# A change to a kernel

A Trainium2 kernel in raw Bass. Each change is traced through the code before it is run; then its result is given, and at the end why.

## The inputs

From the reference program:

~~~python
kernel_name = 'mk_flamingo_gated_d1_seqx_r4_4a5adc'
~~~

The reference program's inputs, by name, type and shape:

~~~text
x: float32 [32, 128, 1024]
ctx_4096: float32 [32, 128, 1024]
g_xattn: float32 [1]
g_ffn: float32 [1]
L0_xattn_Wq: float32 [1024, 1024]
L0_xattn_bq: float32 [1024]
L0_xattn_Wk: float32 [1024, 256]
L0_xattn_bk: float32 [256]
L0_xattn_Wv: float32 [1024, 256]
L0_xattn_bv: float32 [256]
L0_xattn_Wo: float32 [1024, 1024]
L0_xattn_bo: float32 [1024]
L0_ffn_weight: float32 [1024, 1024]
L0_ffn_bias: float32 [1024]
L0_ffn_lora_A: float32 [3, 16, 1024]
L0_ffn_lora_B: float32 [3, 1024, 16]
L0_ffn_lora_start_indices: int32 [4]
~~~

## The kernel

This version passes the check below. Parts that the changes do not touch are left out, as marked.

~~~python
from contextlib import ExitStack
import concourse.bass as bass
from concourse import mybir
F32 = mybir.dt.float32
F32R = mybir.dt.float32r
I32 = mybir.dt.int32
ALU = mybir.AluOpType
ACT = mybir.ActivationFunctionType
AX_X = mybir.AxisListType.X
P = 128
BATCHES = 32
PAIRS = BATCHES // 2
EMBED = 1024
KC = EMBED // P
NUM_KV = 8
GROUPS = 4
DH = 32
KVD = NUM_KV * DH
HALF = EMBED // 2
UNITS = 8
SCALE = float(DH) ** -0.5
EPS = 1e-5
ADAPTERS = 3
RANK = 16
LR = ADAPTERS * RANK
LO_ROW = 64
STACK = LO_ROW + LR
DMA = 16
HOMES = 188 * 1024
TERMS = 3
GROUP_MM = KC * TERMS
PAIR_GROUPS = 12
FIRST_Q = 4
Q_STACK_TERMS = (0, 0, 1)
K_STACK_TERMS = (0, 1, 0)
S_ROWS = 3 * DH
class Step:
    def __init__(self, offset, loop=0, per=1):
        self.n = loop * per + offset
        self.offset, self.loop, self.per = offset, loop, per
    def __add__(self, k):
        return Step(self.offset + k, self.loop, self.per)
    def const(self):
        return isinstance(self.n, int)
    def within(self, count):
        return not self.const() or 0 <= self.n < count
    def at(self, n):
        return self.const() and self.n == n
    def slot(self, k):
        return self.n % k if self.const() else self.offset % k
    def uses(self, k):
        return self.n // k if self.const() else self.loop * (self.per // k) + self.offset // k
def need(engine, semaphore, count):
    if not isinstance(count, int) or count > 0:
        engine.wait_ge(semaphore, count)
def unit_of(a, s):
    return (a, s) if s >= 0 else (a + (-1), s + UNITS)
def flat(t):
    return t.rearrange("p a b -> p (a b)") if len(t.shape) == 3 else t.rearrange("p a b c -> p (a b c)")
def wide_k(t):
    return t.rearrange("p (k n) -> p k n", k=2)
class Memory:
    def __init__(self, nc, ctx):
        def sb(name, shape, dt=F32):
            return ctx.enter_context(nc.sbuf_tensor(name, shape, dt))
        def sem(name):
            return ctx.enter_context(nc.semaphore(name))
        def pair(name, shape, dt=F32):
            return [sb(f"{name}{i}", shape, dt) for i in range(2)]
        def hi_lo(name, shape):
            return [sb(f"{name}_{t}", shape, F32R) for t in ("hi", "lo")]
        self.sem = sem
        start, size = nc.bump_sbuf(HOMES)
        def home(name, shape, dt, offset):
            assert 0 <= offset < size - start
            return nc.alloc_sbuf_tensor_at(name, shape, dt, offset=start + offset)
        KB = 1024
# ... lines 78 to 92 left out
        self.probs = [home(f"probs{i}", [P, GROUPS, P], F32, 2 * i * KB) for i in range(4)]
        self.probsT = [home(f"probsT{i}", [P, GROUPS, P], F32, (8 + 2 * i) * KB) for i in range(4)]
# ... lines 95 to 99 left out
        self.x_nat = [home(f"x_nat{i}", [P, EMBED], F32, (32 + 4 * i) * KB) for i in range(2)]
        self.atT = [home(f"atT_{t}", [P, KC, P], F32R, (32 + 4 * i) * KB) for i, t in enumerate(("hi", "lo"))]
        self.x2T = [x2T_even, self.atT]
        self.k_stack = [home(f"k_stack{i}", [P, 4, 2, P], F32R, (40 + 4 * i) * KB) for i in range(2)]
        self.k_out = [home(f"k_out_{t}", [P, 2, 2, P], F32R, (44 + 2 * i) * KB) for i, t in enumerate(("hi", "lo"))]
        self.raw_x = [home(f"raw_x{i}", [P, EMBED], F32, (48 + 4 * i) * KB) for i in range(2)]
        self.x1 = [home(f"x1_{i}", [P, EMBED], F32, (40 + 4 * i) * KB) for i in range(4)]
        self.bo_row = home("bo_row", [P, EMBED], F32, 56 * KB)
        self.x2_row = home("x2_row", [P, EMBED], F32, 56 * KB)
        self.q_ring = [[sb(f"q_ring{i}_{t}", [P, 2, 2, P], F32R) for t in ("hi", "lo")] for i in range(2)]
        self.v_out = sb("v_out", [P, 2, KVD])
        self.moments = pair("moments", [P, P, 2])
        self.values = pair("values", [P, KVD])
        self.la = sb("la", [P, KC, LR])
        self.uT = sb("uT", [STACK, P], F32R)
        self.u_odd = sb("u_odd", [LR, P])
        self.bq_col = sb("bq_col", [P, KC])
        self.bk_col = sb("bk_col", [P, 2])
        self.bv_row = sb("bv_row", [P, KVD])
        self.gates = sb("gates", [P, 2])
        self.tanhs = sb("tanhs", [P, 2])
        self.mask = sb("mask", [P, BATCHES])
        self.row_f = sb("row_f", [P, 1])
        self.ident = sb("ident", [P, P])
        self.minus_half = sb("minus_half", [P, 1])
        self.row_max, self.neg_max, self.row_sum, self.inv_sum = (
            sb(n, [P, UNITS, GROUPS]) for n in ("row_max", "neg_max", "row_sum", "inv_sum"))
        self.stats = pair("stats", [P, 2, 6])
        self.mean_var = pair("mean_var", [P, 2])
        self.var_eps = pair("var_eps", [P, 1])
        self.rstd = sb("rstd", [P, 1])
        self.starts_i, self.starts_f = sb("starts_i", [P, ADAPTERS + 1], I32), sb("starts_f", [P, ADAPTERS + 1])
        self.batch_i, self.batch_f = sb("batch_i", [P, BATCHES], I32), sb("batch_f", [P, BATCHES])
        self.begun = sb("begun", [P, BATCHES])
        self.row_i, self.row_step, self.begun_at = sb("row_i", [P, 1], I32), sb("row_step", [P, 1]), sb("begun_at", [P, 1])
        bank = [ctx.enter_context(nc.psum_tensor(f"bank{i}", [P, HALF], F32)) for i in range(8)]
        self.p_ps = bank[4:8]
        self.score_ps, self.turn_ps, self.at_ps, self.o_ps = bank[0:2], bank[2:4], bank[4], bank[5:7]
        self.f_ps, self.u_ps = bank[0:2], [bank[4], bank[7]]
        self.moments_dram = nc.dram_tensor("moments_d", (BATCHES, P, 2), F32).ap()
        self.q_dram = nc.dram_tensor("queries", (PAIRS, 2, P, 2, EMBED), F32).ap()
        self.k_dram = nc.dram_tensor("keys", (PAIRS, 2, P, 2, KVD), F32).ap()
        self.v_dram = nc.dram_tensor("values_d", (PAIRS, P, 2, KVD), F32).ap()
        self.x1_dram = nc.dram_tensor("attended", (BATCHES, P, EMBED), F32).ap()
class Signals:
    def __init__(self, sem):
        def two(name):
            return [sem(f"{name}{i}") for i in range(2)]
# ... lines 148 to 152 left out
        self.projected, self.p_hi, self.drained = sem("projected"), sem("p_hi"), sem("drained")
        self.q_stored, self.k_stored, self.v_stored = two("q_stored"), sem("k_stored"), sem("v_stored")
# ... lines 155 to 158 left out
        self.bq_loaded, self.bk_loaded, self.bv_loaded = sem("bq_loaded"), sem("bk_loaded"), sem("bv_loaded")
        self.gates_loaded, self.gates_ready = sem("gates_loaded"), sem("gates_ready")
        self.bo_loaded, self.bo_scaled = sem("bo_loaded"), sem("bo_scaled")
        self.ident_zeroed, self.ident_ready = sem("ident_zeroed"), sem("ident_ready")
        self.wo_loaded = [sem(f"wo_loaded{i}") for i in range(8)]
        self.wo_hi, self.wo_lo = sem("wo_hi"), [sem("wo_lo_by_dve"), sem("wo_lo_by_pool")]
        self.qk_loaded, self.v_loaded, self.x_in_loaded = two("qk_loaded"), two("v_loaded"), two("x_in_loaded")
        self.scored, self.row_max_ready, self.neg_max_ready = sem("scored"), sem("row_max_ready"), sem("neg_max_ready")
        self.exp_done, self.inv_ready, self.probs_ready = sem("exp_done"), sem("inv_ready"), sem("probs_ready")
        self.probs_turned, self.probsT_ready = sem("probs_turned"), [sem("probsT_by_act"), sem("probsT_by_dve")]
        self.values_summed, self.at_hi, self.at_lo = sem("values_summed"), sem("at_hi"), sem("at_lo")
        self.x_biased, self.o_done, self.x1_ready = sem("x_biased"), sem("o_done"), sem("x1_ready")
        self.x1_stored = two("x1_stored")
        self.wf_loaded = [sem(f"wf_loaded{i}") for i in range(8)]
        self.wf_hi, self.wf_lo = sem("wf_hi"), [sem("wf_lo_by_dve"), sem("wf_lo_by_pool")]
        self.la_loaded = sem("la_loaded")
        self.lb_zeroed, self.lb_loaded, self.lb_hi, self.lb_lo = (
            sem(n) for n in ("lb_zeroed", "lb_loaded", "lb_hi_ready", "lb_lo_ready"))
        self.ones_set = sem("ones_set")
# ... lines 178 to 184 left out
        self.f_done, self.out_ready, self.out_stored = sem("f_done"), sem("out_ready"), two("out_stored")
def q_slot(kv):
    return kv // 2 % 2, kv // 4
def by_turns(sems, w):
    return sems[w % 2], w // 2 + 1
def projection_loop(engine, slot):
    def body(i):
        for s in range(PAIR_GROUPS):
            slot(i, s)
    body(Step(0))
    with engine.Fori(0, PAIRS - 3) as loop:
        body(Step(1, loop))
    body(Step(PAIRS - 2))
    for s in range(FIRST_Q):
        slot(Step(PAIRS - 1), s)
def attention_loop(engine, body):
    body(Step(0))
    body(Step(1))
    with engine.Fori(0, 14) as loop:
        body(Step(2, loop, 2))
        body(Step(3, loop, 2))
    for n in range(30, BATCHES + 1):
        body(Step(n))
def feed_forward_loop(engine, body):
    body(Step(0))
    with engine.Fori(0, 7) as loop:
        for k in range(1, 5):
            body(Step(k, loop, 4))
    for n in range(29, BATCHES + 1):
        body(Step(n))
LAST = Step(PAIRS - 1)
ALL_GROUPS = PAIRS * PAIR_GROUPS
KEYS_AND_VALUES_DONE = ALL_GROUPS - PAIR_GROUPS + FIRST_Q
def w_piece(m, w):
    k = 2 * (w % 4)
    if w < 8:
        return [t[:, k:k + 2, w // 4 * KVD:(w // 4 + 1) * KVD] for t in m.wkv + [m.wkv_raw]]
    return [t[:, k:k + 2, (w // 4 - 2) * HALF:(w // 4 - 1) * HALF] for t in m.wide + [m.wide_raw]]
def wo_piece(m, w):
    k = 2 * (w % 4)
    return [t[:, k:k + 2, :] for t in m.wos[w // 4] + [m.wo_raw[w // 4]]]
def wf_piece(m, w):
    k = 2 * (w % 4)
    return [t[:, k:k + 2, :] for t in m.wfs[w // 4] + [m.wf_raw[w // 4]]]
def sync_program(nc, sp, m, g, args):
    wk_v, wv_v, wq_v, wo_v, wf_v = (args[n].rearrange("(k p) n -> p k n", p=P) for n in ("wk", "wv", "wq", "wo", "w_t"))
    def load_c(i, b):
        if not i.within(PAIRS):
            return
        src = args["ctx"][i.n * 2 + b]
        need(sp, g.projected, i.n * PAIR_GROUPS - PAIR_GROUPS + FIRST_Q)
        sp.dma_start(m.cT_raw[:, :, b, :], src.rearrange("p (k t) -> p k t", k=KC)).then_inc(g.c_loaded[b], DMA)
    def load_xt(i, b):
        if not i.within(PAIRS):
            return
        src = args["x_t"][i.n * 2 + b]
        need(sp, g.x_lo, i.n * 2 - 1 + b)
        sp.dma_start(m.raw_x[b][:, :], src).then_inc(g.xt_loaded[b], DMA)
    def load_x_nat(i, b):
        if not i.within(PAIRS):
            return
        src = args["x"][i.n * 2 + b]
        need(sp, g.stats_ready, i.n * 4 - 2 + 2 * b)
        sp.dma_start(m.x_nat[b][:, :], src).then_inc(g.x_nat_loaded[b], DMA)
    def store_moments(i, b):
        if not i.within(PAIRS):
            return
        dst = m.moments_dram[i.n * 2 + b]
        need(sp, g.rstd_ready, i.n * 2 + b + 1)
        sp.dma_start(dst, m.mean_var[b][:, :]).then_inc(g.moments_stored[b], DMA)
    def spread_moments(i, b):
# ... lines 256 to 259 left out
        src = m.moments_dram[i.n * 2 + b]
        need(sp, g.moments_stored[b], i.n * DMA + DMA)
        sp.dma_start(m.moments[b][:, :, :], src.partition_broadcast(P)).then_inc(
            g.moments_loaded[b], DMA)
    def store_q(i, cp):
        if not i.within(PAIRS):
            return
        dst = [m.q_dram[i.n, t, :, :, cp * 2 * P:(cp + 1) * 2 * P] for t in range(2)]
        need(sp, g.drained, i.n * PAIR_GROUPS + FIRST_Q + 2 * cp + 2)
        for t in range(2):
            sp.dma_start(dst[t],
                         m.q_ring[cp % 2][t][:, :, :, :].rearrange("p b c q -> p b (c q)").bitcast(F32)).then_inc(
                             g.q_stored[cp % 2], DMA)
    def store_k(i):
        dst = [m.k_dram[i.n, t] for t in range(2)]
        need(sp, g.drained, i.n * PAIR_GROUPS + 2)
        for t in range(2):
            sp.dma_start(dst[t], m.k_out[t][:, :, :, :].rearrange("p b h q -> p b (h q)").bitcast(F32)).then_inc(
                g.k_stored, DMA)
    def store_v(i):
        dst = m.v_dram[i.n]
        need(sp, g.drained, i.n * PAIR_GROUPS + 4)
        sp.dma_start(dst, m.v_out[:, :, :]).then_inc(g.v_stored, DMA)
    def load_w(w):
        k = 2 * (w % 4)
        src = (wk_v[:, k:k + 2, :], wv_v[:, k:k + 2, :], wq_v[:, k:k + 2, 0:HALF], wq_v[:, k:k + 2, HALF:])[w // 4]
        sp.dma_start(w_piece(m, w)[2], src).then_inc(g.w_loaded[w], DMA)
    def load_wo(h):
        sp.wait_ge(g.projected, KEYS_AND_VALUES_DONE + 4 * h)
        for w in range(4 * h, 4 * h + 4):
            k = 2 * (w % 4)
            sp.dma_start(wo_piece(m, w)[2], wo_v[:, k:k + 2, h * HALF:(h + 1) * HALF]).then_inc(
                g.wo_loaded[w], DMA)
    def load_wf(h):
        for w in range(4 * h, 4 * h + 4):
            k = 2 * (w % 4)
            sp.dma_start(wf_piece(m, w)[2], wf_v[:, k:k + 2, h * HALF:(h + 1) * HALF]).then_inc(
                g.wf_loaded[w], DMA)
    def projection(i, s):
# ... lines 299 to 319 left out
    def load_q_stack(b):
        if not b.within(BATCHES):
            return
        if b.const() and b.n == 2:
            for i in range(2):
                sp.wait_ge(g.q_stored[i], PAIRS * 4 * DMA)
        par = b.slot(2)
        src = [m.q_dram[b.uses(2), t, :, par, :] for t in range(2)]
        need(sp, g.scored, b.n * UNITS - UNITS)
        for row, t in enumerate(Q_STACK_TERMS):
            sp.dma_start(m.q_stack[par][row * DH:(row + 1) * DH, :, :, :].rearrange("p j c q -> p j (c q)").bitcast(F32),
                         src[t].rearrange("(j d) n -> d j n", d=DH)).then_inc(
                             g.qk_loaded[par], DMA)
    def load_k_stack(b):
        if not b.within(BATCHES):
            return
        par = b.slot(2)
        src = [m.k_dram[b.uses(2), t, :, par, :] for t in range(2)]
        for row, t in enumerate(K_STACK_TERMS):
            sp.dma_start(m.k_stack[par][row * DH:(row + 1) * DH, :, :, :].rearrange("p r h q -> p r (h q)").bitcast(F32),
                         src[t].rearrange("(r d) n -> d r n", d=DH)).then_inc(
                             g.qk_loaded[par], DMA)
    def load_values(b):
        if not b.within(BATCHES):
            return
        par = b.slot(2)
        src = m.v_dram[b.uses(2), :, par, :]
        need(sp, g.values_summed, b.n * 2 - 2)
        sp.dma_start(m.values[par][:, :], src).then_inc(g.v_loaded[par], DMA)
    def load_x_in(b):
        if not b.within(BATCHES):
            return
        par = b.slot(2)
        need(sp, g.x1_ready, b.n * 2 - 2)
        sp.dma_start(m.raw_x[par][:, :], args["x"][b.n]).then_inc(g.x_in_loaded[par], DMA)
    def store_x1(b):
        if not b.within(BATCHES):
            return
        par = b.slot(2)
        need(sp, g.x1_ready, b.n * 2 + 2)
        sp.dma_start(m.x1_dram[b.n], m.x1_out[par][:, :]).then_inc(g.x1_stored[par], DMA)
    def load_x1(b):
        if not b.within(BATCHES):
# ... lines 363 to 366 left out
        else:
            stored = BATCHES // 2 * DMA
            need(sp, g.out_ready, b.n * 2 - 6)
        sp.wait_ge(g.x1_stored[b.slot(2)], stored)
        sp.dma_start(m.x1[b.slot(4)][:, :], m.x1_dram[b.n]).then_inc(g.x1_loaded[b.slot(4)], DMA)
    def attention(a):
        if a.at(0):
            for b in range(2):
                sp.wait_ge(g.x_lo, 2 * PAIRS - 1 + b)
                load_x_in(Step(b))
            load_wo(0)
            store_v(LAST)
            sp.wait_ge(g.k_stored, PAIRS * 2 * DMA)
            load_q_stack(Step(1))
            load_k_stack(Step(1))
            load_values(Step(1))
            store_q(LAST, 0)
            store_q(LAST, 1)
            load_wo(1)
            store_q(LAST, 2)
            store_q(LAST, 3)
        else:
            store_x1(a + (-2))
            if not a.at(1):
                load_x_in(a)
        if not a.at(0):
            load_values(a + 1)
        if a.at(1):
            sp.dma_start(m.la[:, :, :], args["lora_a_t"].rearrange("(k p) r -> p k r", p=P)).then_inc(g.la_loaded, DMA)
        if a.at(BATCHES - 2):
            sp.wait_ge(g.lb_zeroed, 1)
            for rows, src in ((slice(0, LR), args["lora_b_t"]), (slice(LR, LR + 1), args["bias"].unsqueeze(0)),
                              (slice(LO_ROW, STACK), args["lora_b_t"])):
                sp.dma_start(m.lb_raw[rows, :], src).then_inc(g.lb_loaded, DMA)
            load_wf(0)
        if a.at(BATCHES - 1):
            load_x1(Step(0))
            sp.wait_ge(g.scored, BATCHES * UNITS)
            load_x1(Step(1))
            load_wf(1)
        if a.at(BATCHES):
            load_x1(Step(2))
            store_x1(a + (-1))
        load_q_stack(a + 2)
        if (a + 2).within(BATCHES):
            load_k_stack(a + 2)
    def store_out(b):
        if not b.within(BATCHES):
            return
        need(sp, g.out_ready, b.n * 2 + 2)
        sp.dma_start(args["out"][b.n], m.out_sb[b.slot(2)][:, :]).then_inc(g.out_stored[b.slot(2)], DMA)
    def feed_forward(i):
        store_out(i + (-1))
        load_x1(i + 3)
# ... lines 421 to 432 left out
    sp.dma_start(m.bq_col[:, :], args["bq"].rearrange("(c p) -> p c", p=P),
                 allow_slow_non_contiguous=True).then_inc(g.bq_loaded, DMA)
    sp.dma_start(m.bk_col[:, :], args["bk"].rearrange("(h p) -> p h", p=P),
                 allow_slow_non_contiguous=True).then_inc(g.bk_loaded, DMA)
    sp.dma_start(m.bv_row[:, :], args["bv"].partition_broadcast(P)).then_inc(g.bv_loaded, DMA)
    for w in range(8, 16):
# ... lines 439 to 441 left out
    for dst, src in ((m.gates[:, 0:1], args["g_xattn"]), (m.gates[:, 1:2], args["g_ffn"])):
        sp.dma_start(dst, src.partition_broadcast(P)).then_inc(g.gates_loaded, DMA)
    sp.dma_start(m.bo_row[:, :], args["bo"].partition_broadcast(P)).then_inc(g.bo_loaded, DMA)
    for b in range(2):
        store_moments(Step(1), b)
    for b in range(2):
        spread_moments(Step(1), b)
    projection_loop(sp, projection)
    load_q_stack(Step(0))
    load_k_stack(Step(0))
    load_values(Step(0))
    attention_loop(sp, attention)
    feed_forward_loop(sp, feed_forward)
    for i in range(2):
        sp.wait_ge(g.out_stored[i], DMA * (BATCHES // 2))
def tensor_program(nc, pe, m, g):
    def project(i, group, first, n):
        bank = m.p_ps[group % 4]
        for r in range(first, first + n):
            k, term = divmod(r, TERMS)
            if r == 0:
                need(pe, g.drained, i.n * PAIR_GROUPS + group - 3)
                need(pe, g.x_lo if group >= FIRST_Q else g.c_lo, i.n * 2 + 2)
            if i.at(0) and r % (2 * TERMS) == 0:
                w = k // 2 + (0 if group < 2 else 4 if group < FIRST_Q else 8 if group < FIRST_Q + 4 else 12)
                pe.wait_ge(*by_turns(g.w_lo, w))
            if group < 2:
                out = bank[:, 0:2 * P]
                weights = m.wkv[term % 2][:, k, group * P:(group + 1) * P]
                data = m.cT[term // 2][:, k].rearrange("p b t -> p (b t)")
            elif group < FIRST_Q:
                out = bank[:, 0:KVD]
                weights = m.cT[term // 2][:, k, group - 2, :]
                data = m.wkv[term % 2][:, k, KVD:]
            else:
                out = bank[:, 0:2 * P]
                weights = m.wide[term % 2][:, k, (group - FIRST_Q) * P:(group - FIRST_Q + 1) * P]
                data = m.xT[term // 2][:, k].rearrange("p b t -> p (b t)")
            mm = nc.tensor.matmul(out, weights, data, start=(r == 0), stop=(r == GROUP_MM - 1))
        if first + n == GROUP_MM:
            mm.then_inc(g.projected, 1)
    def scores(b, s):
        if not b.within(BATCHES):
            return
        half, r = divmod(s, GROUPS)
        par = b.slot(2)
        if s == 0:
            need(pe, g.qk_loaded[par], b.uses(2) * 6 * DMA + 6 * DMA)
        need(pe, g.exp_done, b.n * UNITS + s - 1)
        for j in range(GROUPS):
            mm = nc.tensor.matmul(m.score_ps[s % 2][:, j * P:(j + 1) * P],
                                  m.q_stack[par][0:S_ROWS, j, s, :],
                                  m.k_stack[par][0:S_ROWS, r, half, :], start=True, stop=True)
        mm.then_inc(g.scored, 1)
    def turn_probs(b, s):
        if not b.within(BATCHES):
            return
        need(pe, g.probs_ready, b.n * UNITS + s + 1)
        need(pe, g.probsT_ready[s % 2], b.n * 4 + s // 2)
        for j in range(GROUPS):
            mm = nc.tensor.transpose(m.turn_ps[s % 2][:, j * P:(j + 1) * P], m.probs[s % 4][:, j, :], m.ident[:, :])
        mm.then_inc(g.probs_turned, 1)
    def sum_values(b, half):
        if not b.within(BATCHES):
            return
        par = b.slot(2)
        if half == 0:
            need(pe, g.v_loaded[par], b.uses(2) * DMA + DMA)
        if b.at(0) and half == 0:
            pe.wait_ge(g.drained, ALL_GROUPS - 3)
        need(pe, g.at_lo, b.n * 2 + half)
        for by in range(2):
            need(pe, g.probsT_ready[by], b.n * 4 + half * 2 + 2)
        for r in range(4):
            kv = 4 * half + r
            mm = nc.tensor.matmul(m.at_ps[r * DH:(r + 1) * DH, :], m.values[par][:, kv * DH:(kv + 1) * DH],
                                  flat(m.probsT[r][:, :, :]), start=True, stop=True)
        mm.then_inc(g.values_summed, 1)
    def out_projection(b, first, n):
        if not b.within(BATCHES):
            return
        for q in range(first, first + n):
            quarter, r = divmod(q, GROUP_MM // 2)
            half, h = divmod(quarter, 2)
            k, term = 4 * half + r // TERMS, r % TERMS
            if r == 0:
                need(pe, g.at_lo, b.n * 2 + half + 1)
                if half == 0:
                    need(pe, g.x1_ready, b.n * 2 + h - 1)
            if b.at(0) and r % (2 * TERMS) == 0:
                pe.wait_ge(*by_turns(g.wo_lo, 4 * h + k // 2))
                if q == 0:
                    pe.wait_ge(g.drained, ALL_GROUPS)
            mm = nc.tensor.matmul(m.o_ps[h][:, :], m.atT[term // 2][:, k, :], m.wos[h][term % 2][:, k, :],
                                  start=(half == 0 and r == 0), stop=(half == 1 and r == GROUP_MM // 2 - 1))
            if half == 1 and r == GROUP_MM // 2 - 1:
                mm.then_inc(g.o_done, 1)
    def fill(a, s, part):
        if a.at(0):
            project(LAST, FIRST_Q + s, 12 * part, 12)
        else:
            out_projection(a + (-1), 6 * s + 3 * part, 3)
    def attention(a):
        for s in range(UNITS):
            scores(a, s)
            fill(a, s, 0)
            if s == 6:
                sum_values(a, 0)
            if s == 2:
                sum_values(a + (-1), 1)
            turn_probs(*unit_of(a, s - 2))
            if a.at(BATCHES) and s == 5:
                turn_x2(Step(0))
            fill(a, s, 1)
    def turn_x2(b):
        if not b.within(BATCHES):
            return
        need(pe, g.x2_ready, b.n + 1)
        for f in range(2):
            if b.at(0):
                pe.wait_ge(g.probsT_ready[f], BATCHES * 4)
            need(pe, g.x2_lo, b.n * 2 + f - 1)
            for c in range(4):
                k = 4 * f + c
                mm = nc.tensor.transpose(m.turn_ps[f][:, c * P:(c + 1) * P], m.x2_row[:, k * P:(k + 1) * P], m.ident[:, :])
            mm.then_inc(g.x2_turned, 1)
    def lora_down(b):
        if not b.within(BATCHES):
            return
        if b.at(0):
            pe.wait_ge(g.la_loaded, DMA)
            pe.wait_ge(g.at_lo, 2 * BATCHES)
        need(pe, g.x2_full, b.n * 2 + 2)
        need(pe, g.u_lo, b.n)
        for k in range(KC):
            row = LO_ROW * (k % 2)
            mm = nc.tensor.matmul(m.u_ps[k % 2][row:row + LR, 0:P], m.la[:, k, :], m.x2_full[b.slot(2)][:, k, :],
                                  start=(k < 2), stop=(k >= KC - 2))
        mm.then_inc(g.u_done, 1)
    def feed(b, h):
        if not b.within(BATCHES):
            return
        if b.at(0):
            pe.wait_ge(g.exp_done, BATCHES * UNITS)
        need(pe, g.x2_lo, b.n * 2 + 2)
        need(pe, g.out_ready, b.n * 2 + h - 1)
# ... lines 588 to 599 left out
        nc.tensor.matmul(m.f_ps[h][:, :], m.uT[0:LR + 1, :], m.lb_lo[0:LR + 1, cols], start=False,
                         stop=True).then_inc(g.f_done, 1)
    def feed_forward(i):
        lora_down(i)
        feed(i, 0)
        turn_x2(i + 1)
        feed(i, 1)
# ... lines 607 to 610 left out
def scalar_program(nc, act, m, g):
    def split_w(w):
        hi, _, raw = w_piece(m, w)
        act.wait_ge(g.w_loaded[w], DMA)
        nc.scalar.activation(hi, raw, ACT.Copy).then_inc(g.w_hi, 1)
    def split_wo(w):
        hi, _, raw = wo_piece(m, w)
        act.wait_ge(g.wo_loaded[w], DMA)
        nc.scalar.activation(hi, raw, ACT.Copy).then_inc(g.wo_hi, 1)
    def split_wf(w):
        hi, _, raw = wf_piece(m, w)
        act.wait_ge(g.wf_loaded[w], DMA)
        if w == 0:
            act.wait_ge(g.projected, ALL_GROUPS)
        nc.scalar.activation(hi, raw, ACT.Copy).then_inc(g.wf_hi, 1)
    def context_high(i, b):
        if not i.within(PAIRS):
            return
        need(act, g.c_loaded[b], i.n * DMA + DMA)
        need(act, g.projected, i.n * PAIR_GROUPS - PAIR_GROUPS + FIRST_Q)
        nc.scalar.activation(m.cT[0][:, :, b, :], m.cT_raw[:, :, b, :], ACT.Copy).then_inc(g.c_hi, 1)
    def x_high(i, b):
        need(act, g.xn_ready, i.n * 2 + b + 1)
        need(act, g.projected, i.n * PAIR_GROUPS)
        nc.scalar.activation(m.xT[0][:, :, b, :], m.raw_x[b][:, :].rearrange("p (k t) -> p k t", k=KC),
                             ACT.Copy).then_inc(g.x_hi, 1)
    def drain_high(i, group):
        if not i.within(PAIRS) or 2 <= group < FIRST_Q:
# ... lines 639 to 654 left out
    def store_moments(i, b):
        act.wait_ge(g.rstd_ready, b + 1)
        act.dma_start(m.moments_dram[b], m.mean_var[b][:, :]).then_inc(g.moments_stored[b], DMA)
    def spread_moments(i, b):
        act.wait_ge(g.moments_stored[b], DMA)
        act.dma_start(m.moments[b][:, :, :], m.moments_dram[b].partition_broadcast(P)).then_inc(g.moments_loaded[b], DMA)
    def projection(i, s):
        if s == 0:
# ... lines 663 to 677 left out
        if b.at(0) and s == 0:
            act.wait_ge(g.projected, KEYS_AND_VALUES_DONE)
        need(act, g.neg_max_ready, b.n * UNITS + s + 1)
        need(act, g.probs_turned, b.n * UNITS + s - 3)
        for j in range(GROUPS):
            ins = nc.scalar.activation(m.probs[s % 4][:, j, :], m.score_ps[s % 2][:, j * P:(j + 1) * P],
                                       ACT.Exp, bias=m.neg_max[:, s, j:j + 1], scale=SCALE,
                                       accum_out=m.row_sum[:, s, j:j + 1])
        ins.then_inc(g.exp_done, 1)
    def copy_probsT(b, s):
        if not b.within(BATCHES) or s % 2:
            return
        need(act, g.probs_turned, b.n * UNITS + s + 1)
        need(act, g.values_summed, b.n * 2 - 1 + s // 4)
        nc.scalar.activation(flat(m.probsT[s % 4][:, :, :]), m.turn_ps[s % 2][:, :], ACT.Copy).then_inc(g.probsT_ready[0], 1)
    def at_high(b, half):
        if not b.within(BATCHES):
            return
        need(act, g.values_summed, b.n * 2 + half + 1)
        need(act, g.o_done, b.n * 2 - 2 + half)
        nc.scalar.activation(flat(m.atT[0][:, 4 * half:4 * half + 4, :]), m.at_ps[:, :], ACT.Copy).then_inc(g.at_hi, 1)
    def attention(a):
        for s in range(UNITS):
            if a.at(0):
                drain_high(LAST, FIRST_Q + s - 1)
            if a.at(1) and s == 0:
                drain_high(LAST, PAIR_GROUPS - 1)
            exponentials(a, s)
            if s == 6:
                at_high(a, 0)
            if s == 2:
                at_high(a + (-1), 1)
            copy_probsT(*unit_of(a, s - 2))
            if a.at(0) and 2 <= s:
                split_wo(s - 2)
            if a.at(1) and s < 2:
                split_wo(6 + s)
            if a.at(BATCHES - 1):
                if s == 2:
                    act.wait_ge(g.lb_loaded, 3 * DMA)
                    nc.scalar.activation(m.lb_hi[:, :], m.lb_raw[:, :], ACT.Copy).then_inc(g.lb_hi, 1)
                if s >= 4:
                    split_wf(s - 4)
            if a.at(BATCHES):
                if s in (3, 4, 6, 7):
                    split_wf((s if s > 4 else s + 1))
                if s == 5:
                    high_x2(Step(0))
    def high_x2(b):
# ... lines 727 to 730 left out
        for f in range(2):
            need(act, g.x2_turned, b.n * 2 + f + 1)
            part = slice(4 * f, 4 * f + 4)
            nc.scalar.activation(flat(m.x2T[b.slot(2)][0][:, part, :]), m.turn_ps[f][:, :], ACT.Copy).then_inc(g.x2_hi, 1)
            nc.scalar.activation(flat(m.x2_full[b.slot(2)][:, part, :]), m.turn_ps[f][:, :],
                                 ACT.Copy).then_inc(g.x2_full, 1)
    context_high(Step(0), 0)
    context_high(Step(0), 1)
# ... lines 739 to 755 left out
def vector_program(nc, dve, m, g):
    def low_of(piece, sems, count):
        hi, lo, raw = piece
        nc.vector.tensor_tensor(lo, raw, hi, ALU.subtract).then_inc(sems[0], 1)
    def split_w(w):
        dve.wait_ge(g.w_hi, w + 1)
        low_of(w_piece(m, w), g.w_lo, w)
    def split_wo(w):
        dve.wait_ge(g.wo_hi, w + 1)
        low_of(wo_piece(m, w), g.wo_lo, w)
    def split_wf(w):
        dve.wait_ge(g.wf_hi, w + 1)
        low_of(wf_piece(m, w), g.wf_lo, w)
    def x_low(i, b):
        need(dve, g.x_hi, i.n * 2 + b + 1)
        nc.vector.tensor_tensor(m.xT[1][:, :, b, :], m.raw_x[b][:, :].rearrange("p (k t) -> p k t", k=KC),
                                m.xT[0][:, :, b, :], ALU.subtract).then_inc(g.x_lo, 1)
    def drain_low(i, group):
        if not i.within(PAIRS):
            return
        ps = m.p_ps[group % 4][:, 0:2 * P]
        if 2 <= group < FIRST_Q:
            if i.at(0) and group == 2:
                dve.wait_ge(g.bv_loaded, DMA)
            need(dve, g.projected, i.n * PAIR_GROUPS + group + 1)
            need(dve, g.v_stored, i.n * DMA)
            nc.vector.tensor_tensor(m.v_out[:, group - 2, :], ps, m.bv_row[:, :], ALU.add).then_inc(g.drained, 1)
            return
        ps = ps.rearrange("p (b t) -> p b t", b=2)
        if group < 2:
            need(dve, g.p_hi, i.n * 10 + group + 1)
            hi, lo = (t[:, :, group, :] for t in m.k_out)
            bias = m.bk_col[:, group:group + 1]
        else:
            kv = group - FIRST_Q
            need(dve, g.p_hi, i.n * 10 + kv + 3)
            hi, lo = (t[:, :, kv % 2, :] for t in m.q_ring[q_slot(kv)[0]])
            bias = m.bq_col[:, kv:kv + 1]
        nc.vector.scalar_tensor_tensor(out=lo, in0=ps, scalar=bias, in1=hi, op0=ALU.add,
                                       op1=ALU.subtract).then_inc(g.drained, 1)
    def row_stats(i, b):
        if not i.within(PAIRS):
            return
        need(dve, g.x_nat_loaded[b], i.n * DMA + DMA)
        for h in range(2):
            nc.vector.bn_stats(m.stats[b][:, h, :], m.x_nat[b][:, h * HALF:(h + 1) * HALF]).then_inc(g.stats_ready, 1)
    def before_variance(i, b):
        if i.within(PAIRS):
            need(dve, g.stats_ready, i.n * 4 + 2 * b + 2)
            need(dve, g.moments_stored[b], i.n * DMA)
# ... lines 806 to 836 left out
        if i.at(0) and s in (1, 2):
# ... lines 838 to 866 left out
        for at_row, by in ((2 * RANK, 1.0), (LO_ROW, -2.0), (LO_ROW + RANK, 1.0), (LO_ROW + 2 * RANK, 1.0)):
# ... lines 868 to 881 left out
    def maxima(b, s):
        if not b.within(BATCHES):
            return
        need(dve, g.scored, b.n * UNITS + s + 1)
        nc.vector.tensor_reduce(m.row_max[:, s, :], m.score_ps[s % 2][:, :].rearrange("p (g k) -> p g k", g=GROUPS),
                                AX_X, ALU.max).then_inc(g.row_max_ready, 1)
        need(dve, g.row_max_ready, b.n * UNITS + s + 1)
        nc.vector.tensor_scalar(m.neg_max[:, s, :], m.row_max[:, s, :], -SCALE, None, ALU.mult).then_inc(g.neg_max_ready, 1)
    def inverse_sums(b, s):
        if not b.within(BATCHES):
            return
        need(dve, g.exp_done, b.n * UNITS + s + 1)
        nc.vector.reciprocal(m.inv_sum[:, s, :], m.row_sum[:, s, :]).then_inc(g.inv_ready, 1)
    def copy_probsT(b, s):
        if not b.within(BATCHES) or s % 2 == 0:
            return
        need(dve, g.probs_turned, b.n * UNITS + s + 1)
        need(dve, g.values_summed, b.n * 2 - 1 + s // 4)
        nc.vector.tensor_copy(flat(m.probsT[s % 4][:, :, :]), m.turn_ps[s % 2][:, :]).then_inc(g.probsT_ready[1], 1)
    def at_low(b, half):
        if not b.within(BATCHES):
            return
        need(dve, g.at_hi, b.n * 2 + half + 1)
        hi, lo = (flat(t[:, 4 * half:4 * half + 4, :]) for t in m.atT)
        nc.vector.tensor_tensor(lo, m.at_ps[:, :], hi, ALU.subtract).then_inc(g.at_lo, 1)
    def attended(b, h):
        if not b.within(BATCHES):
            return
        par = b.slot(2)
        cols = slice(h * HALF, (h + 1) * HALF)
        need(dve, g.o_done, b.n * 2 + h + 1)
        need(dve, g.x_biased, b.n + 1)
        need(dve, g.x1_stored[par], b.uses(2) * DMA)
        nc.vector.scalar_tensor_tensor(out=m.x1_out[par][:, cols], in0=m.o_ps[h][:, :], scalar=m.tanhs[:, 0:1],
                                       in1=m.raw_x[par][:, cols], op0=ALU.mult, op1=ALU.add).then_inc(g.x1_ready, 1)
    def attention(a):
        for s in range(UNITS):
            maxima(a, s)
            inverse_sums(*unit_of(a, s - 1))
            if s == 0:
                attended(a + (-2), 1)
            if s == 6:
                attended(a + (-1), 0)
                at_low(a, 0)
            if s == 2:
                at_low(a + (-1), 1)
            copy_probsT(*unit_of(a, s - 2))
            if a.at(0):
                drain_low(LAST, FIRST_Q + s - 1)
                if s in (3, 5, 7):
                    split_wo(s - 3)
                if s == 1:
                    dve.wait_ge(g.gates_ready, 1)
                    dve.wait_ge(g.bo_loaded, DMA)
                    nc.vector.tensor_scalar(m.bo_row[:, :], m.bo_row[:, :], m.tanhs[:, 0:1], None,
                                            ALU.mult).then_inc(g.bo_scaled, 1)
            if a.at(1):
                if s == 0:
                    drain_low(LAST, PAIR_GROUPS - 1)
                if s == 1:
                    split_wo(6)
            if a.at(BATCHES - 1):
                if s == 3:
                    dve.wait_ge(g.lb_hi, 1)
                    nc.vector.tensor_tensor(m.lb_lo[0:LR + 1, :], m.lb_raw[0:LR + 1, :], m.lb_hi[0:LR + 1, :],
                                            ALU.subtract).then_inc(g.lb_lo, 1)
                    dve.wait_ge(g.lb_lo, 1)
                if s in (5, 7):
                    split_wf(s - 5)
            if a.at(BATCHES):
                if s == 1:
                    row_stats2(Step(0))
                    before_norm(Step(0))
                    norm(Step(0))
                if s == 4:
                    split_wf(4)
                if s == 6:
                    low_x2(Step(0))
                    split_wf(6)
                if s == 7:
                    row_stats2(Step(1))
                    before_norm(Step(1))
                    norm(Step(1))
                    attended(Step(BATCHES - 1), 1)
    def row_stats2(b):
# ... lines 967 to 972 left out
        for h in range(2):
            nc.vector.bn_stats(m.stats[0][:, h, :], x1[:, h * HALF:(h + 1) * HALF]).then_inc(g.stats2, 1)
    def before_norm(b):
        if b.within(BATCHES):
            need(dve, g.stats2, b.n * 2 + 2)
    def norm(b):
        if not b.within(BATCHES):
            return
        x1 = m.x1[b.slot(4)][:, :]
        nc.vector.bn_aggr(m.mean_var[0][:, :], flat(m.stats[0][:, :, :])).then_inc(g.mean2, 1)
        need(dve, g.mean2, b.n + 1)
        nc.vector.tensor_scalar(m.var_eps[0][:, :], m.mean_var[0][:, 1:2], EPS, None, ALU.add).then_inc(g.var2, 1)
        need(dve, g.rstd2, b.n + 1)
        need(dve, g.x2_turned, b.n * 2)
        nc.vector.tensor_scalar(m.x2_row[:, :], x1, m.mean_var[0][:, 0:1], m.rstd[:, 0:1],
                                ALU.subtract, ALU.mult).then_inc(g.x2_ready, 1)
    def outputs(b, h):
        if not b.within(BATCHES):
            return
        par = b.slot(2)
        cols = slice(h * HALF, (h + 1) * HALF)
        need(dve, g.f_done, b.n * 2 + h + 1)
        if b.const() and b.n < 2:
            dve.wait_ge(g.x1_stored[par], BATCHES // 2 * DMA)
        need(dve, g.out_stored[par], b.uses(2) * DMA)
        nc.vector.scalar_tensor_tensor(out=m.out_sb[par][:, cols], in0=m.f_ps[h][:, :], scalar=m.tanhs[:, 1:2],
                                       in1=m.x1[b.slot(4)][:, cols], op0=ALU.mult, op1=ALU.add).then_inc(g.out_ready, 1)
    def low_x2(b):
        if not b.within(BATCHES):
            return
        for f in range(2):
            need(dve, g.x2_full, b.n * 2 + f + 1)
            hi, lo = (flat(t[:, 4 * f:4 * f + 4, :]) for t in m.x2T[b.slot(2)])
            nc.vector.tensor_tensor(lo, m.turn_ps[f][:, :], hi, ALU.subtract).then_inc(g.x2_lo, 1)
    def split_u(b):
        if not b.within(BATCHES):
# ... lines 1009 to 1054 left out
    def low_of(piece, sems):
        hi, lo, raw = piece
        nc.gpsimd.tensor_tensor(lo, raw, hi, ALU.subtract).then_inc(sems[1], 1)
    def split_w(w):
        pool.wait_ge(g.w_hi, w + 1)
        low_of(w_piece(m, w), g.w_lo)
    def split_wo(w):
        pool.wait_ge(g.wo_hi, w + 1)
        low_of(wo_piece(m, w), g.wo_lo)
    def split_wf(w):
        pool.wait_ge(g.wf_hi, w + 1)
        low_of(wf_piece(m, w), g.wf_lo)
    def context_low(i, b):
        if not i.within(PAIRS):
            return
        need(pool, g.c_hi, i.n * 2 + b + 1)
        nc.gpsimd.tensor_tensor(m.cT[1][:, :, b, :], m.cT_raw[:, :, b, :], m.cT[0][:, :, b, :], ALU.subtract).then_inc(g.c_lo, 1)
# ... lines 1072 to 1100 left out
    def attention(a):
        for s in range(UNITS):
            divide(*unit_of(a, s - 1))
            if s == 4:
                bias_x(a)
            if a.at(0) and s in (4, 6):
                split_wo(s - 3)
            if a.at(1) and s in (0, 2):
                split_wo(5 + s)
            if a.at(BATCHES - 2) and s == 1:
                pool.wait_ge(g.projected, ALL_GROUPS)
                nc.gpsimd.memset(m.lb_raw[:, :], 0.0).then_inc(g.lb_zeroed, 1)
            if a.at(BATCHES - 1) and s in (6, 7):
                split_wf(2 * s - 11)
            if a.at(BATCHES):
                if s == 1:
                    inverse_std2(Step(0))
                if s in (4, 7):
                    split_wf(5 if s == 4 else 7)
                if s == 7:
                    inverse_std2(Step(1))
# ... lines 1122 to 1155 left out
        def _(sp):
            sync_program(nc, sp, m, g, args)
        @block.tensor
        def _(pe):
            tensor_program(nc, pe, m, g)
        @block.scalar
        def _(act):
            scalar_program(nc, act, m, g)
        @block.vector
        def _(dve):
            vector_program(nc, dve, m, g)
        @block.gpsimd
        def _(pool):
            gpsimd_program(nc, pool, m, g)
def kernel(x, ctx_4096, g_xattn, g_ffn, L0_xattn_Wq, L0_xattn_bq, L0_xattn_Wk, L0_xattn_bk, L0_xattn_Wv,
# ... lines 1171 to 1190 left out
    for name, a in ins.items():
        a = np.ascontiguousarray(a)
        arrays[f"in_{name}"] = a
        args.append(nc.dram_tensor(f"in_{name}", a.shape, mybir.dt.from_np(a.dtype), kind="ExternalInput").ap())
    args.append(nc.dram_tensor("out_x", (BATCHES, P, EMBED), F32, kind="ExternalOutput").ap())
# ... lines 1196 to 1199 left out
~~~

## The check

Each version is built for the chip and then run in the instruction-level simulator with its race detector on. The run must end, and the outputs must be finite and agree with the reference within bounds. A version can fail by a data race, a semaphore race, a deadlock, NaN or inf, wrong values, a read of memory that it has not written, or a refusal by the build. The simulator fills memory that was never written with NaN and refuses most reads of bytes that still belong to an earlier tile.

## Change 1, to the kernel above

~~~diff
--- before.py
+++ after.py
@@ -26,11 +26,12 @@
 LO_ROW = 64
 STACK = LO_ROW + LR
 DMA = 16
-HOMES = 188 * 1024
+HOMES = 200 * 1024
 TERMS = 3
 GROUP_MM = KC * TERMS
 PAIR_GROUPS = 12
 FIRST_Q = 4
+BLOCKS = P // 32
 Q_STACK_TERMS = (0, 0, 1)
 K_STACK_TERMS = (0, 1, 0)
 S_ROWS = 3 * DH
@@ -106,10 +107,11 @@
         self.x1 = [home(f"x1_{i}", [P, EMBED], F32, (40 + 4 * i) * KB) for i in range(4)]
         self.bo_row = home("bo_row", [P, EMBED], F32, 56 * KB)
         self.x2_row = home("x2_row", [P, EMBED], F32, 56 * KB)
-        self.q_ring = [[sb(f"q_ring{i}_{t}", [P, 2, 2, P], F32R) for t in ("hi", "lo")] for i in range(2)]
-        self.v_out = sb("v_out", [P, 2, KVD])
-        self.moments = pair("moments", [P, P, 2])
-        self.values = pair("values", [P, KVD])
+        self.q_ring = [[home(f"q_ring{i}_{t}", [P, 2, 2, P], F32R, (192 + 4 * i + 2 * j) * KB)
+                        for j, t in enumerate(("hi", "lo"))] for i in range(2)]
+        self.moments = [home(f"moments{i}", [P, P, 2], F32, (188 + i) * KB) for i in range(2)]
+        self.v_out = home("v_out", [P, 2, KVD], F32, 190 * KB)
+        self.values = [home(f"values{i}", [P, BLOCKS, KVD], F32, (188 + 4 * i) * KB) for i in range(2)]
         self.la = sb("la", [P, KC, LR])
         self.uT = sb("uT", [STACK, P], F32R)
         self.u_odd = sb("u_odd", [LR, P])
@@ -132,10 +134,14 @@
         self.batch_i, self.batch_f = sb("batch_i", [P, BATCHES], I32), sb("batch_f", [P, BATCHES])
         self.begun = sb("begun", [P, BATCHES])
         self.row_i, self.row_step, self.begun_at = sb("row_i", [P, 1], I32), sb("row_step", [P, 1]), sb("begun_at", [P, 1])
-        bank = [ctx.enter_context(nc.psum_tensor(f"bank{i}", [P, HALF], F32)) for i in range(8)]
-        self.p_ps = bank[4:8]
-        self.score_ps, self.turn_ps, self.at_ps, self.o_ps = bank[0:2], bank[2:4], bank[4], bank[5:7]
-        self.f_ps, self.u_ps = bank[0:2], [bank[4], bank[7]]
+        def banks(name, n):
+            t = ctx.enter_context(nc.psum_tensor(name, [P, n, HALF], F32))
+            return t, [t[:, i, :] for i in range(n)]
+        _, self.score_ps = banks("score_ps", 2)
+        self.at_ps, at = banks("at_ps", 4)
+        _, self.o_ps = banks("o_ps", 2)
+        self.p_ps = at[2:4] + self.o_ps
+        self.f_ps, self.turn_ps, self.u_ps = self.score_ps, at[0:2], at[2:4]
         self.moments_dram = nc.dram_tensor("moments_d", (BATCHES, P, 2), F32).ap()
         self.q_dram = nc.dram_tensor("queries", (PAIRS, 2, P, 2, EMBED), F32).ap()
         self.k_dram = nc.dram_tensor("keys", (PAIRS, 2, P, 2, KVD), F32).ap()
@@ -165,7 +171,7 @@
         self.qk_loaded, self.v_loaded, self.x_in_loaded = two("qk_loaded"), two("v_loaded"), two("x_in_loaded")
         self.scored, self.row_max_ready, self.neg_max_ready = sem("scored"), sem("row_max_ready"), sem("neg_max_ready")
         self.exp_done, self.inv_ready, self.probs_ready = sem("exp_done"), sem("inv_ready"), sem("probs_ready")
-        self.probs_turned, self.probsT_ready = sem("probs_turned"), [sem("probsT_by_act"), sem("probsT_by_dve")]
+        self.probs_turned = sem("probs_turned")
         self.values_summed, self.at_hi, self.at_lo = sem("values_summed"), sem("at_hi"), sem("at_lo")
         self.x_biased, self.o_done, self.x1_ready = sem("x_biased"), sem("o_done"), sem("x1_ready")
         self.x1_stored = two("x1_stored")
@@ -226,6 +232,10 @@
 def wf_piece(m, w):
     k = 2 * (w % 4)
     return [t[:, k:k + 2, :] for t in m.wfs[w // 4] + [m.wf_raw[w // 4]]]
+def at_sums(m):
+    return m.at_ps[:, :, 0:P].rearrange("p a (g j) -> p a g j", g=GROUPS)
+def at_blocks(t, half):
+    return t[:, 4 * half:4 * half + 4, :].rearrange("p g (a j) -> p a g j", a=BLOCKS)
 def sync_program(nc, sp, m, g, args):
     wk_v, wv_v, wq_v, wo_v, wf_v = (args[n].rearrange("(k p) n -> p k n", p=P) for n in ("wk", "wv", "wq", "wo", "w_t"))
     def load_c(i, b):
@@ -343,9 +353,10 @@
         if not b.within(BATCHES):
             return
         par = b.slot(2)
-        src = m.v_dram[b.uses(2), :, par, :]
+        src = m.v_dram[b.uses(2), :, par, :].rearrange("(k i) n -> i k n", i=32)
         need(sp, g.values_summed, b.n * 2 - 2)
-        sp.dma_start(m.values[par][:, :], src).then_inc(g.v_loaded[par], DMA)
+        for a in range(BLOCKS):
+            sp.dma_start(m.values[par][32 * a:32 * a + 32, :, :], src).then_inc(g.v_loaded[par], DMA)
     def load_x_in(b):
         if not b.within(BATCHES):
             return
@@ -379,11 +390,14 @@
             sp.wait_ge(g.k_stored, PAIRS * 2 * DMA)
             load_q_stack(Step(1))
             load_k_stack(Step(1))
-            load_values(Step(1))
+            sp.wait_ge(g.v_stored, PAIRS * DMA)
+            load_values(Step(0))
             store_q(LAST, 0)
             store_q(LAST, 1)
             load_wo(1)
             store_q(LAST, 2)
+            sp.wait_ge(g.q_stored[0], PAIRS * 4 * DMA)
+            load_values(Step(1))
             store_q(LAST, 3)
         else:
             store_x1(a + (-2))
@@ -449,7 +463,6 @@
     projection_loop(sp, projection)
     load_q_stack(Step(0))
     load_k_stack(Step(0))
-    load_values(Step(0))
     attention_loop(sp, attention)
     feed_forward_loop(sp, feed_forward)
     for i in range(2):
@@ -493,29 +506,26 @@
                                   m.q_stack[par][0:S_ROWS, j, s, :],
                                   m.k_stack[par][0:S_ROWS, r, half, :], start=True, stop=True)
         mm.then_inc(g.scored, 1)
-    def turn_probs(b, s):
-        if not b.within(BATCHES):
-            return
-        need(pe, g.probs_ready, b.n * UNITS + s + 1)
-        need(pe, g.probsT_ready[s % 2], b.n * 4 + s // 2)
-        for j in range(GROUPS):
-            mm = nc.tensor.transpose(m.turn_ps[s % 2][:, j * P:(j + 1) * P], m.probs[s % 4][:, j, :], m.ident[:, :])
-        mm.then_inc(g.probs_turned, 1)
+    def before_values(b, half):
+        if not b.within(BATCHES):
+            return
+        if b.at(0) and half == 0:
+            pe.wait_ge(g.drained, ALL_GROUPS - 2)
+        if half == 0:
+            need(pe, g.v_loaded[b.slot(2)], (b.uses(2) + 1) * (BLOCKS * DMA))
+        need(pe, g.at_lo, b.n * 2 + half)
+        need(pe, g.probs_turned, b.n * UNITS + 4 * half + 4)
     def sum_values(b, half):
         if not b.within(BATCHES):
             return
-        par = b.slot(2)
-        if half == 0:
-            need(pe, g.v_loaded[par], b.uses(2) * DMA + DMA)
-        if b.at(0) and half == 0:
-            pe.wait_ge(g.drained, ALL_GROUPS - 3)
-        need(pe, g.at_lo, b.n * 2 + half)
-        for by in range(2):
-            need(pe, g.probsT_ready[by], b.n * 4 + half * 2 + 2)
-        for r in range(4):
-            kv = 4 * half + r
-            mm = nc.tensor.matmul(m.at_ps[r * DH:(r + 1) * DH, :], m.values[par][:, kv * DH:(kv + 1) * DH],
-                                  flat(m.probsT[r][:, :, :]), start=True, stop=True)
+        for k in range(BLOCKS):
+            for a in range(BLOCKS):
+                rows = slice(32 * a, 32 * a + 32)
+                for r in range(4):
+                    kv = 4 * half + r
+                    mm = nc.tensor.matmul(m.at_ps[r * DH:(r + 1) * DH, a, 0:P],
+                                          m.values[b.slot(2)][rows, k, kv * DH:(kv + 1) * DH],
+                                          m.probsT[r][rows, :, 32 * k:32 * k + 32], start=(k == 0), stop=(k == BLOCKS - 1))
         mm.then_inc(g.values_summed, 1)
     def out_projection(b, first, n):
         if not b.within(BATCHES):
@@ -537,10 +547,17 @@
             if half == 1 and r == GROUP_MM // 2 - 1:
                 mm.then_inc(g.o_done, 1)
     def fill(a, s, part):
-        if a.at(0):
-            project(LAST, FIRST_Q + s, 12 * part, 12)
-        else:
-            out_projection(a + (-1), 6 * s + 3 * part, 3)
+        summed = {(6, 0): (a, 0), (2, 0): (a + (-1), 1)}.get((s, part))
+        first, n = (12 * part, 12) if a.at(0) else (6 * s + 3 * part, 3)
+        def some(first, n):
+            if a.at(0):
+                project(LAST, FIRST_Q + s, first, n)
+            else:
+                out_projection(a + (-1), first, n)
+        some(first, n - 1)
+        if summed:
+            before_values(*summed)
+        some(first + n - 1, 1)
     def attention(a):
         for s in range(UNITS):
             scores(a, s)
@@ -549,7 +566,6 @@
                 sum_values(a, 0)
             if s == 2:
                 sum_values(a + (-1), 1)
-            turn_probs(*unit_of(a, s - 2))
             if a.at(BATCHES) and s == 5:
                 turn_x2(Step(0))
             fill(a, s, 1)
@@ -559,7 +575,7 @@
         need(pe, g.x2_ready, b.n + 1)
         for f in range(2):
             if b.at(0):
-                pe.wait_ge(g.probsT_ready[f], BATCHES * 4)
+                pe.wait_ge(g.at_lo, BATCHES * 2)
             need(pe, g.x2_lo, b.n * 2 + f - 1)
             for c in range(4):
                 k = 4 * f + c
@@ -684,18 +700,12 @@
                                        ACT.Exp, bias=m.neg_max[:, s, j:j + 1], scale=SCALE,
                                        accum_out=m.row_sum[:, s, j:j + 1])
         ins.then_inc(g.exp_done, 1)
-    def copy_probsT(b, s):
-        if not b.within(BATCHES) or s % 2:
-            return
-        need(act, g.probs_turned, b.n * UNITS + s + 1)
-        need(act, g.values_summed, b.n * 2 - 1 + s // 4)
-        nc.scalar.activation(flat(m.probsT[s % 4][:, :, :]), m.turn_ps[s % 2][:, :], ACT.Copy).then_inc(g.probsT_ready[0], 1)
     def at_high(b, half):
         if not b.within(BATCHES):
             return
         need(act, g.values_summed, b.n * 2 + half + 1)
         need(act, g.o_done, b.n * 2 - 2 + half)
-        nc.scalar.activation(flat(m.atT[0][:, 4 * half:4 * half + 4, :]), m.at_ps[:, :], ACT.Copy).then_inc(g.at_hi, 1)
+        nc.scalar.activation(at_blocks(m.atT[0], half), at_sums(m), ACT.Copy).then_inc(g.at_hi, 1)
     def attention(a):
         for s in range(UNITS):
             if a.at(0):
@@ -707,7 +717,6 @@
                 at_high(a, 0)
             if s == 2:
                 at_high(a + (-1), 1)
-            copy_probsT(*unit_of(a, s - 2))
             if a.at(0) and 2 <= s:
                 split_wo(s - 2)
             if a.at(1) and s < 2:
@@ -892,18 +901,18 @@
             return
         need(dve, g.exp_done, b.n * UNITS + s + 1)
         nc.vector.reciprocal(m.inv_sum[:, s, :], m.row_sum[:, s, :]).then_inc(g.inv_ready, 1)
-    def copy_probsT(b, s):
-        if not b.within(BATCHES) or s % 2 == 0:
-            return
-        need(dve, g.probs_turned, b.n * UNITS + s + 1)
+    def turn_probs(b, s):
+        if not b.within(BATCHES):
+            return
+        need(dve, g.probs_ready, b.n * UNITS + s + 1)
         need(dve, g.values_summed, b.n * 2 - 1 + s // 4)
-        nc.vector.tensor_copy(flat(m.probsT[s % 4][:, :, :]), m.turn_ps[s % 2][:, :]).then_inc(g.probsT_ready[1], 1)
+        nc.vector.transpose(flat(m.probsT[s % 4][:, :, :]), flat(m.probs[s % 4][:, :, :])).then_inc(g.probs_turned, 1)
     def at_low(b, half):
         if not b.within(BATCHES):
             return
         need(dve, g.at_hi, b.n * 2 + half + 1)
-        hi, lo = (flat(t[:, 4 * half:4 * half + 4, :]) for t in m.atT)
-        nc.vector.tensor_tensor(lo, m.at_ps[:, :], hi, ALU.subtract).then_inc(g.at_lo, 1)
+        hi, lo = (at_blocks(t, half) for t in m.atT)
+        nc.vector.tensor_tensor(lo, at_sums(m), hi, ALU.subtract).then_inc(g.at_lo, 1)
     def attended(b, h):
         if not b.within(BATCHES):
             return
@@ -925,7 +934,7 @@
                 at_low(a, 0)
             if s == 2:
                 at_low(a + (-1), 1)
-            copy_probsT(*unit_of(a, s - 2))
+            turn_probs(*unit_of(a, s - 2))
             if a.at(0):
                 drain_low(LAST, FIRST_Q + s - 1)
                 if s in (3, 5, 7):
~~~

### Trace

1. The diff in order.
- `HOMES` grows from 188 to 200 KiB, and `BLOCKS = 4` is added.
- `q_ring`, `moments`, `v_out` and `values` become homes at 188 to 200 KiB. `values` grows to `[P, 4, 256]`.
- PSUM is regrouped into `score_ps` (2 banks), `at_ps` (4) and `o_ps` (2). `p_ps` is `at[2:4] + o_ps`, `turn_ps` is `at[0:2]`, and `u_ps` is `at[2:4]`.
- The semaphore pair `probsT_ready` goes, and helpers `at_sums` and `at_blocks` come in.
- `load_values` becomes four DMAs, and its calls for batches 0 and 1 move.
- PE loses `turn_probs` and gains `before_values`. `sum_values` becomes 64 small matmuls, and `fill` places the waits.
- `turn_x2` waits on `at_lo`. ACT loses `copy_probsT`, and `at_high` uses the new views.
- DVE gets `turn_probs` in place of `copy_probsT`, and `at_low` uses the new views.

2. Space. The old `sb` tensors were `q_ring` 4 x 2 KiB, `v_out` 2 KiB, `moments` 2 x 1 KiB and `values` 2 x 1 KiB, so 14 KiB leaves and 12 KiB arrives in homes. The total falls by 2 KiB. The homes end at 192 + 4 + 2 + 2 = 200 KiB, inside the area. PSUM is 2 + 4 + 2 = 8 banks.

3. Aliases in the homes. `values0` covers 188 to 192 KiB, which is `moments0`, `moments1` and `v_out`. SP runs `sp.wait_ge(g.v_stored, PAIRS * DMA)` before `load_values(Step(0))`, which covers `v_out`. The `x_lo` waits at the start of `attention(0)` follow the last projected x, which needs the moments (the lines of `centre` and `scale` are left out). `values1` covers 192 to 196 KiB, `q_ring[0]`. Each pair stores that ring four times (cp 0 and 2, two terms), and the wait is `PAIRS * 4 * DMA`. Both reuses have a wait.

4. Arithmetic of the new sum. The Trainium skill's VectorE page says its transpose works on independent 32x32 blocks, so `probsT[32a+i, g, 32k+j] = probs[32a+j, g, 32k+i]`. `values[32a+i, k, n]` holds value row 32k+i, from `"(k i) n -> i k n"`, copied into each block a. Contracting over i and adding over k gives query 32a+j in bank a. `at_blocks` places (a, g, j) at chunk g, column 32a+j. The layout agrees with the old one.

5. Accumulation groups. Output (a, r) sits in bank a and quadrant r, and `start=(k == 0)` fires once for each such pair. The skill's PSUM page makes the zero region one bank by the quadrants written, so no group clears another's bits. Row tile a always writes bank a, so two row tiles never share a bank. Operands start at 0, 32, 64 or 96, which are legal tile positions. `at_sums` is `[P, 4, 4, 32]`, three free dimensions.

6. Does DVE overwrite `probsT` too early now that PE's transpose no longer orders it? `turn_probs(b, 4)` waits only `values_summed >= 2b`, while `sum_values(b, 0)` makes it 2b + 1. In DVE's s = 6 the earlier `at_low(a, 0)` waits `at_hi >= 2a + 1`, and ACT's `at_high` waits `values_summed >= 2a + 1`. For unit (a, 0), `at_low(a-1, 1)` at s = 2 precedes it likewise. These waits restore the order.

7. `turn_x2(0)` writes `at[0:2]` after `at_lo >= 64`. `at_low(31, 1)` is issued at DVE s = 2 of a = 32, ahead of what s = 5 on PE needs. `lora_down(0)` waits the same count before banks `at[2:4]`. Both reuses of these banks wait for the last attention read.

8. First trip of `before_values`. At a = 0, PE projects groups 4 to 11 of the last pair, one per s. Group 8 uses `p_ps[0] = at[2]` and group 9 uses `p_ps[1] = at[3]`. Both must be drained before the sums overwrite those banks, so the wait grew from `ALL_GROUPS - 3` (189) to `ALL_GROUPS - 2` (190). Can 190 be reached?

9. `ALL_GROUPS` is 16 x 12 = 192. Fifteen pairs give 180, and the last pair's groups 0 to g bring it to 180 + g + 1. Count 189 is groups 0 to 8, and 190 needs group 9. The printed increments of `drained` are in `drain_low`, one per group, and the store counts (`i.n * PAIR_GROUPS + FIRST_Q + 2 * cp + 2`) agree with that. Part of ACT's `drain_high` is left out, but an additional increment there would break those counts.

10. DVE at a = 0 calls `drain_low(LAST, FIRST_Q + s - 1)`: s = 0 drains group 3, s = 5 drains group 8, and s = 6 drains group 9. So after s = 5 the count is 189. Within s = 6 the order is `maxima(0, 6)`, `inverse_sums(0, 5)`, `attended(-1, 0)` which returns, `at_low(a, 0)`, `turn_probs(0, 4)`, and only then `drain_low(LAST, 9)`.

11. Following the waits: `at_low(0, 0)` needs `at_hi >= 1`. ACT's `at_high(0, 0)` needs `values_summed >= 1`. That increment ends PE's `sum_values(0, 0)`, which stands after `fill(0, 6, 0)`. There `summed` is (0, 0), so before the last of 12 matmuls PE executes `pe.wait_ge(g.drained, 190)`. Count 190 comes from the `drain_low` that DVE can reach only after `at_low(0, 0)`. PE waits for DVE, DVE for ACT, and ACT for PE.

12. Could another path break the cycle? The old wait of 189 was met at s = 5, before `at_low`, so the old order had no cycle. The diff touches the DVE loop only by replacing `copy_probsT` with `turn_probs`, and leaves `drain_low` after `at_low`. The queue executes waits in program order, so no timing helps. SP also stalls, since `store_q(LAST, 2)` needs 180 + 4 + 4 + 2 = 190.

13. Are the needs before that point satisfiable? `probs_turned >= 4` needs `turn_probs(0, 3)` at DVE s = 5, after `probs_ready` for unit 3, and `values_summed >= -1` is no wait. `load_values(0)` waits for the last V store, which needs `drained >= 184`. So the engines do arrive at s = 6.

14. Weighing: space, layout, accumulation and buffer reuse closed on printed lines. The cycle of steps 10 and 11 is met on every schedule in the first attention batch, before any output is written. The forecast is a deadlock among PE, DVE and ACT at a = 0, s = 6.

Verdict before the run: it deadlocks (chance of passing: 3 in 100).

### Result

The version deadlocked.

~~~text
DeadlockException: Deadlock detected!
simulate(): machine quiescent with 31 timeline(s) still parked — deadlock:
  core 0 I-2078: parked on SemWait { wait: SyncWait { sync_type: semaphore, id: 135, ant_name: Some("drained"), wait_mode: sem_ge_imm, wait_value: Some(190), wait_reg: None }, receive_overhead_ns: 12 }
  core 0 I-417: parked on SemWait { wait: SyncWait { sync_type: semaphore, id: 135, ant_name: Some("drained"), wait_mode: sem_ge_imm, wait_value: Some(190), wait_reg: None }, receive_overhead_ns: 0 }
  core 0 I-4542: parked on SemWait { wait: SyncWait { sync_type: semaphore, id: 182, ant_name: Some("values_summed"), wait_mode: sem_ge_imm, wait_value: Some(1), wait_reg: None }, receive_overhead_ns: 8 }
  core 0 I-5453: parked on SemWait { wait: SyncWait { sync_type: semaphore, id: 183, ant_name: Some("at_hi"), wait_mode: sem_ge_imm, wait_value: Some(1), wait_reg: None }, receive_overhead_ns: 7 }
[cut]
~~~

## Trying a fix

Steps 10 and 11 found it: I-2078 and I-417 are parked on `drained` 190, I-4542 on `values_summed` 1, I-5453 on `at_hi` 1. The list is cut. Group 9 must drain before `at_low(0, 0)`; `at_low` must stay ahead of `turn_probs`, as step 6 requires.

~~~diff
--- before.py
+++ after.py
@@ -928,4 +928,6 @@
             maxima(a, s)
             inverse_sums(*unit_of(a, s - 1))
+            if a.at(0):
+                drain_low(LAST, FIRST_Q + s - 1)
             if s == 0:
                 attended(a + (-2), 1)
@@ -937,5 +939,4 @@
             turn_probs(*unit_of(a, s - 2))
             if a.at(0):
-                drain_low(LAST, FIRST_Q + s - 1)
                 if s in (3, 5, 7):
                     split_wo(s - 3)
~~~

At s = 6, `drain_low(LAST, 9)` needs ACT's drain of group 9, which precedes `at_high(0, 0)`, and group 9's projection, which ended at s = 5. So `drained` reaches 190 before DVE waits for `at_hi`. Counts and space stay unchanged, and `at_low` still precedes `turn_probs(0, 4)`. The remaining risk is a fault behind the deadlock, in the left-out aliases or in the regrouped PSUM. Chance of passing: 82 in 100.

The patched version passed the check.

The run confirms that group 9's early drain ends the circular wait and that no second fault shows in the check; the patched version was not run on a chip. The lines of `drain_high` are partly left out, so that ACT can drain group 9 before `at_high(0, 0)` rests on the run. It cures the fault. The call moved in all eight trips of batch 0, though only s = 6 needed it, so in trips 2 to 7 DVE's `turn_probs` now queues behind the drain. Nothing of the change is given up.

## Why change 1 failed

The rule comes from the code: each engine runs its queue in order, so a count must not depend on an instruction queued behind a wait that, directly or through other engines, only an instruction after the waiter's own wait can release. Before the change, 189 sufficed, and group 8's drain supplied it a trip earlier. A chip would hang too (not run): the Trainium skill's page on hangs lists an unsatisfiable set of semaphore waits as a cause.

The trace in hindsight. Steps 10 and 11 decided it and hold; the second wait on 190 fits the SP stall in step 12. Step 9 leaned on `drain_high`, which is partly left out; the deadlock and the pass of the patched version agree with its count of one increment per group. Step 3 leaned on left-out `centre` and `scale` for the moments, so step 14's "closed on printed lines" says too much for that reuse; the patched version keeps the reuse and passed.

To carry over. When a change raises a wait count, find the instruction that supplies the new last increment and check that it does not stand, on its own engine, behind a wait that depends, directly or through other engines, on an instruction after the raised wait.
